# A change to a kernel

A Trainium2 kernel in Tile. Each change is traced through the code before it is run; then its result is given, and at the end why.

## The inputs

From the reference program:

~~~python
kernel_name = 'mk_gnn_resnorm_d4_gnn_r16_0c8bf1'
~~~

The reference program's inputs, by name, type and shape:

~~~text
x: float32 [6250, 256]
src: int32 [106250]
dst: int32 [106250]
edge_weight: float32 [106250]
L0_gnn_weight: float32 [256, 256]
L0_gnn_attn_l: float32 [4, 64]
L0_gnn_attn_r: float32 [4, 64]
L1_gnn_W: float32 [256, 256]
L2_gnn_W1: float32 [256, 256]
L2_gnn_b1: float32 [256]
L2_gnn_W2: float32 [256, 256]
L2_gnn_b2: float32 [256]
L3_gnn_W: float32 [256, 256]
~~~

## The kernel

This version passes the check below. Parts that the changes do not touch are left out, as marked.

~~~python
from contextlib import ExitStack
from itertools import chain
import concourse.bass as bass
import concourse.tile as tile
from concourse import mybir
from concourse.bass import ds
from concourse.masks import make_identity
from concourse._compat import with_exitstack
F32 = mybir.dt.float32
BF = mybir.dt.bfloat16
I32 = mybir.dt.int32
F16 = mybir.dt.float16
U16 = mybir.dt.uint16
AF = mybir.ActivationFunctionType
OP = mybir.AluOpType
# ... lines 16 to 18 left out
PSUM = bass.MemoryType.PSUM
DRAM = bass.MemoryType.DRAM
P = 128
N = 6250
D = 256
E = 106250
NB = 49
NP = NB * P
NE = 831
ETAIL = E - (NE - 1) * P
NG = 7
TR = 119
NS = 880
H, DH = 4, 64
GB = 7
EPS = 1e-5
PAD_NODE = 7680
RC = 4
CW = 416
SC = 8
W = 32
# ... lines 40 to 42 left out
GR = 16
NGR = 392
CAP = 3
TS = CAP + 1
NGP = 416
NGT = NGP * TS // P
LX = 4
KW = NB * GR
ST = 42
KC = 5
PC = 4
BC = 5
PARTS = ((0, 10), (10, 20), (20, NB))
MAXC = 255
RING = 12
# ... lines 58 to 63 stand in the diff
ER = 125
EC = 850
class Graph:
    def __init__(self, ctx, tc):
        self.tc, self.nc = tc, tc.nc
        nc = tc.nc
        self.keep = ctx.enter_context(tc.tile_pool(name="base", bufs=1))
        self.dram = ctx.enter_context(tc.tile_pool(name="bram", bufs=1, space=DRAM))
        self.ident = self.keep.tile([P, P], F32, name="ident")
        make_identity(nc, self.ident)
# ... lines 74 to 86 left out
    def load(self, pool, x, src, dst, edge_weight, w0, attn_l, attn_r):
        nc, V, S, SY = self.nc, self.nc.vector, self.nc.scalar, self.nc.sync
        self.big = big = self.keep.tile([P, NB * P // 2], F32, name="big")
# ... lines 90 to 104 left out
        def copy(to, a):
            S.dma_start(to.rearrange("(p e) -> p e", p=ER), a.rearrange("(p e) -> p e", p=ER))
# ... lines 107 to 109 left out
        self.W0 = self.weight(w0, "W0", SY)
        SY.dma_start(X[:, :LX, :], x[:LX * P, :].rearrange("(b p) d -> p b d", p=P))
        self.AL, self.AR = self.bcast(attn_l, "AL", SY), self.bcast(attn_r, "AR", SY)
# ... lines 113 to 121 left out
    def load_late(self, w1, w2a, b2a, w2b, b2b):
        SY = self.nc.sync
        self.W1, self.W2A, self.W2B = (self.weight(w, n, SY) for w, n in
                                       ((w1, "W1"), (w2a, "W2A"), (w2b, "W2B")))
        self.B2A, self.B2B = self.bcast(b2a, "B2A", SY), self.bcast(b2b, "B2B", SY)
def unfit_edges(g, dst, load):
    tc, nc = g.tc, g.nc
    V, S, T, SY, G = nc.vector, nc.scalar, nc.tensor, nc.sync, nc.gpsimd
    bad_i = g.keep.tile([1, 1], I32, name="bad_i")
    with tc.tile_pool(name="chk", bufs=1) as ck, \
            tc.tile_pool(name="psC", bufs=1, space=PSUM) as ps, tc.manual_schedule():
# ... lines 133 to 141 left out
        ends = ck.tile([TR, 2 * NG + 1], F32, name="ends")
# ... lines 143 to 151 left out
        V.tensor_single_scalar(grp, seq, 4, op=OP.arith_shift_right)
# ... lines 153 to 156 left out
        for i, to in enumerate((fi, la)):
# ... lines 158 to 187 left out
        V.reduce_max(most, over, axis=AX.X)
# ... lines 189 to 207 left out
def sorted_edges(ctx, gr, x, src, dst, edge_weight, w0, attn_l, attn_r, w1, w2a, b2a, w2b, b2b, w3,
                 out):
    tc, nc = gr.tc, gr.nc
    V, S, G, T, SY = nc.vector, nc.scalar, nc.gpsimd, nc.tensor, nc.sync
    ident, cols, ones = gr.ident, gr.cols, gr.ones
    gr.load_late(w1, w2a, b2a, w2b, b2b)
    X, W1, W2A, W2B, B2A, B2B = gr.X, gr.W1, gr.W2A, gr.W2B, gr.B2A, gr.B2B
    HP = gr.XP.bitcast(BF).rearrange("p (b j d) -> p b j d", j=3, d=D)
    epad, wpad = gr.epad, gr.wpad
    keep = ctx.enter_context(tc.tile_pool(name="keep", bufs=1))
    dram = ctx.enter_context(tc.tile_pool(name="dram", bufs=1, space=DRAM))
    rows = ctx.enter_context(tc.tile_pool(name="rows", bufs=2))
# ... lines 220 to 228 left out
    cnt_s = keep.tile([P, NB], F32, name="cnt_s")
    dis1 = keep.tile([P, NB], F32, name="dis1")
    dis2 = keep.tile([P, NB], F32, name="dis2")
    dis3 = keep.tile([P, NB], F32, name="dis3")
    ext = dram.tile([LX * P, D + H], F32, name="ext")
    alt = dram.tile([P * NB, H], F32, name="alt")
    tables = [dram.tile([NP, D], F32, name=f"h{i}") for i in range(3)]
    xs = [dram.tile([NP, D], F32, name=f"x{i}") for i in range(3)]
    adj = dram.tile([NB, P, NP], BF, name="adj")
# ... lines 238 to 240 left out
    def turned(psum, xin, tag="tr", bufs=1):
        pt = psum.tile([P, 2, P], F32, name="tr", tag=tag, bufs=bufs)
        for k in range(2):
            T.transpose(pt[:, k, :], xin[:, k * P:(k + 1) * P], ident)
        xT = rows.tile([P, 2, P], F32, name="xT", bufs=3)
        S.copy(xT, pt)
        return xT
    def times(psum, xT, W, tag="mm", bufs=1):
        ph = psum.tile([P, D], F32, name="mm", tag=tag, bufs=bufs)
        for k in range(2):
            T.matmul(ph, xT[:, k, :], W[:, k, :], start=k == 0, stop=k == 1)
        return ph
    def rsqrt_begin(d, shape):
        s = rows.tile(shape, F32, name="rs", bufs=3)
        S.activation(s, d, AF.Sqrt)
        return s
    def rsqrt_end(y, d, s):
# ... lines 258 to 260 left out
        V.tensor_scalar(s, s, -0.5, 1.5, op0=OP.mult, op1=OP.add)
        V.tensor_mul(y, y, s)
    def rsqrt(y, d, shape):
        rsqrt_end(y, d, rsqrt_begin(d, shape))
    def norm_begin(y, n):
        mv = rows.tile([P, n, 2], F32, name="mv", bufs=3)
        for j in range(n):
            st = rows.tile([P, 6], F32, name="st")
            V.bn_stats(st, y[:, j, :])
# ... lines 270 to 276 stand in the diff
        for j in range(n):
            V.tensor_scalar(to[:, j, :], y[:, j, :], mv[:, j, 0:1], rs[:, j:j + 1],
                            op0=OP.subtract, op1=OP.mult)
    def inverse_root(pool, y, d, least):
        mk = pool.tile([P, NB], F32, name="mk")
        dd = pool.tile([P, NB], F32, name="dd")
        V.tensor_single_scalar(mk, d, 0.0, op=OP.is_gt)
# ... lines 284 to 286 left out
    R = GR + 1
    relT = gr.big[:, :NGT * P // 2].bitcast(BF)
    wT = gr.big[:, NGT * P // 2:NGT * P // 2 + NGT * P]
    sel_b = keep.tile([P, 2 * R - 1], BF, name="sel_b")
# ... lines 291 to 294 left out
    def node_sums(pool, ps, tag, pbufs, htag, bufs, weighted, sums):
        half = NGR * TS // 2
        quar = half // 2
        for c in range(2):
            sl = slice(c * half, (c + 1) * half)
            pc = [ps.tile([R, 512], F32, name="pc", tag=tag, bufs=pbufs) for _ in range(2)]
            for r in range(R):
                oh = pool.tile([P, half], F32 if weighted else BF, name="oh", tag=htag, bufs=bufs)
# ... lines 303 to 305 left out
                else:
                    V.tensor_single_scalar(oh, relT[:, sl], float(r - 1), op=OP.is_equal)
                sel = (sel_f if weighted else sel_b)[:, R - 1 - r:2 * R - 1 - r]
                for h in range(2):
                    T.matmul(pc[h][:, :quar], sel, oh[:, h * quar:(h + 1) * quar], start=r == 0,
                             stop=r == R - 1)
                yield
            for h in range(2):
                V.reduce_sum(sums[:, (2 * c + h) * NGR // 4:(2 * c + h + 1) * NGR // 4],
                             pc[h][:, :quar].rearrange("r (g s) -> r g s", s=TS), axis=AX.X)
            yield
    def by_nodes(ps, tag, bufs, sums, cb, cnt):
        pn = ps.tile([NB, P // GR, R], F32, name="pn", tag=tag, bufs=bufs)
        for j in range(P // GR):
            T.transpose(pn[:, j, :], sums[:, j::P // GR], ident[:R, :R])
        V.tensor_copy(cb, pn[:, :, 1:])
        pb = ps.tile([P, NB], F32, name="pb", tag=tag, bufs=bufs)
        T.transpose(pb, cb.rearrange("b j r -> b (j r)"), ident[:NB, :NB])
        V.tensor_copy(cnt, pb)
    def weigh(bg, ps):
        sums = gr.W0.rearrange("p k d -> p (k d)")[:R, :NGR]
        yield from node_sums(bg, ps, "w", 3, "ok", 2, True, sums)
        by_nodes(ps, "w", 3, sums, gr.AL[:NB, :P].rearrange("b (j r) -> b j r", r=GR), cnt_w)
        yield
        V.tensor_scalar_add(cnt_w, cnt_w, 1.0)
        inverse_root(rows, dis2, cnt_w, 1e-34)
        weighed.append(True)
# ... lines 333 to 349 stand in the diff
            for j0 in range(0, n, 6):
                c = min(6, n - j0)
                _, at = nc.values_load_multi_w_load_instructions(
                    starts[0:1, q0 + j0:q0 + j0 + c], engines=[SPE], min_val=0, max_val=E,
                    skip_runtime_bounds_check_because="a count of edges")
# ... lines 355 to 360 stand in the diff
                            op1=OP.add)
            far = bg.tile([ST * CAP, P], F32, name="far", bufs=1)
            V.tensor_scalar(far[:m], rel[:m], float(GR), 1600.0, op0=OP.is_ge, op1=OP.mult)
            si = bg.tile([ST * CAP, 2, P], I32, name="si", bufs=1)
            V.tensor_single_scalar(si[:m, 0, :], st[:m, 1, :], 7, op=OP.arith_shift_right)
            V.tensor_single_scalar(si[:m, 1, :], st[:m, 1, :], P - 1, op=OP.bitwise_and)
            k3 = bg.tile([ST * CAP, 3, P], F32, name="k3", bufs=1)
            V.tensor_add(k3[:m, 2, :], si[:m, 0, :], far[:m])
            V.tensor_scalar(rel[:m], rel[:m], float(GR), None, op0=OP.min)
            V.scalar_tensor_tensor(k3[:m, 0, :], si[:m, 0, :], float(GR), rel[:m], op0=OP.mult,
                                   op1=OP.add)
# ... lines 372 to 436 stand in the diff
                acc = ps.tile([P, D], F32, name="da", bufs=1)
                for k in range(NB):
                    for j in range(3):
                        T.matmul(acc, AT[:, k, :], HP[:, k, j, :], start=k == 0 and j == 0,
                                 stop=k == NB - 1 and j == 2)
                    if k % SB == SB - 1:
# ... lines 443 to 457 stand in the diff
    built = []
    ident_b = keep.tile([P, P], BF, name="ident_b")
    V.tensor_copy(ident_b, ident)
    one_order = tc.manual_schedule()
    with one_order:
        with tc.tile_pool(name="first", bufs=1) as ft, \
                tc.tile_pool(name="work", bufs=2) as wk, \
                tc.tile_pool(name="psA", bufs=1, space=PSUM) as ps:
            used = [NB * D]
            def room(n):
                used[0] += n
                return gr.XP[:, used[0] - n:used[0]]
            g16 = ft.tile([P, NGP], F32, name="g16")
            G.iota(g16, pattern=[[GR, NGP]], base=0, channel_multiplier=0, allow_small_or_imprecise_dtypes=True)
# ... lines 472 to 474 left out
            G.iota(gi, pattern=[[P // TS * GR, NGT]], base=0, channel_multiplier=GR // TS)
# ... lines 476 to 479 left out
            ones_b = ft.tile([P, 1], BF, name="ones_b")
            V.memset(ones_b, 1.0)
            d0c = ft.tile([P, NG], F32, name="d0c")
            V.tensor_copy(d0c, gr.d_t[:, :, 0])
            lt = room(NG * NGP // 2).bitcast(BF).rearrange("p (k g) -> p k g", k=NG)
# ... lines 485 to 518 left out
            def turned_edges(t, f):
# ... lines 520 to 523 left out
                for k0 in range(0, NG, 4):
                    n = min(4, NG - k0)
                    pt = ps.tile([P, 4, P], F32, name="te", tag="et", bufs=2)
# ... lines 527 to 533 left out
            ahead = {}
            def turn(b):
                if b < NB:
                    ahead[b] = turned(ps, X[:, b, :], tag="tr", bufs=2)
            def attend(b):
                turn(b + 1)
                xT = ahead.pop(b)
                pa = pax[:, b, :] if b < LX else pal[:, b - LX, :]
# ... lines 542 to 571 left out
            def turned_slots(t, to):
                for k0 in range(0, NGT, 4):
                    n = min(4, NGT - k0)
                    pt = ps.tile([P, 4, P], F32, name="ts", tag="et", bufs=2)
# ... lines 576 to 618 left out
            row = ft.tile([1, P], F32, name="row")
# ... lines 620 to 638 left out
            def begin(i):
                z = wk.tile([P, GB, H], F32, name="z")
                V.tensor_add(z, lg.pop(i), xg[i][:, :, D:])
                V.scalar_tensor_tensor(z, z, 0.01, z, op0=OP.mult, op1=OP.max)
                m = wk.tile([P, GB], F32, name="m")
                V.reduce_max(m, z, axis=AX.X)
                V.tensor_sub(z, z, m[:, :, None].to_broadcast([P, GB, H]))
                S.activation(z, z, AF.Exp)
                return z, m
            def middle(i, z, m):
                V.reduce_sum(m, z, axis=AX.X)
                V.reciprocal(m, m)
                V.tensor_mul(z, z, m[:, :, None].to_broadcast([P, GB, H]))
                g = xg.pop(i)[:, :, :D].rearrange("p j (h d) -> p j h d", h=H)
                V.tensor_mul(g, g, z[:, :, :, None].to_broadcast([P, GB, H, DH]))
                tm = wk.tile([P, GB, DH], F32, name="tm")
                V.tensor_add(tm, g[:, :, 0, :], g[:, :, 1, :])
                for h in range(2, H):
                    V.tensor_add(tm, tm, g[:, :, h, :])
# ... lines 658 to 664 stand in the diff
                rsqrt_end(rs[:, :, 0], va, s)
                V.scalar_tensor_tensor(sh[:, :, 0], mv[:, :, 0], -1.0, rs[:, :, 0], op0=OP.mult, op1=OP.mult)
                d = dis1[:, i * GB:(i + 1) * GB]
                V.tensor_mul(rs[:, :, 1], rs[:, :, 0], d)
                V.tensor_mul(sh[:, :, 1], sh[:, :, 0], d)
                for j in range(GB):
                    b = i * GB + j
                    h = wk.tile([P, D], F32, name="h0", bufs=4)
                    S.activation(h, X[:, b, :], AF.Identity, bias=sh[:, j, 1:2], scale=rs[:, j, 1:2])
                    SY.dma_start(tables[0][b * P:(b + 1) * P, :], h)
                for j in range(GB):
                    b = i * GB + j
                    S.activation(X[:, b, :], X[:, b, :], AF.Identity, bias=sh[:, j, 0:1],
                                 scale=rs[:, j, 0:1])
                SY.dma_start(xs[0][i * GB * P:(i + 1) * GB * P, :].rearrange("(b p) d -> p b d", p=P),
# ... lines 680 to 684 left out
            last = None
            for i in range(ng):
                if i + 3 < ng:
                    gather_ext(i + 3)
                if i + 2 < ng:
                    gather_alt(i + 2)
                zm = begin(i)
                if last:
# ... lines 693 to 712 stand in the diff
                oh = hot.tile([P, 2 * Q4, W], F32, name="oh", bufs=3)
                V.tensor_tensor(oh[:, :n, :], cols[:, None, :W].to_broadcast([P, n, W]),
                                e_rel[:, t0:t0 + n, None].to_broadcast([P, n, W]), op=OP.is_equal)
                if weighted:
                    V.tensor_mul(oh[:, :n, :], oh[:, :n, :],
                                 e_w[:, t0:t0 + n, None].to_broadcast([P, n, W]))
                oq = hot.tile([P, 2, WQ], F32, name="oq", bufs=3)
                V.tensor_tensor(oq[:, :nq, :], cols[:, None, :WQ].to_broadcast([P, nq, WQ]),
                                q_rel[:, q0:q0 + nq, None].to_broadcast([P, nq, WQ]), op=OP.is_equal)
                return oh, oq
            def aggregate(layer, table, weighted, sides, finish, nb=NB, first=0):
                hots, at, busy, ready = {0: heads(0, weighted)}, None, [], []
# ... lines 725 to 730 stand in the diff
                    for h in range(2):
                        T.matmul(p2[:, h, :], part[:m, h * P:(h + 1) * P], oq[:m, q % 2, :],
                                 start=True, stop=True)
                    reach = min(NB - 1, REACH + min(b for b in range(NB) if q < DONE[b]))
                    assert FIRST[layer] + reach < begun[0], (layer, q)
                    c = at[q % 8]
                    V.tensor_add(ACT_[:, :, ds(c, WQ)], ACT_[:, :, ds(c, WQ)], p2)
                    ready.extend(b for b in range(nb) if DONE[b] == q + 1)
                for q in range(last):
                    if q % 2 == 0 and q + 2 < last:
                        hots[q // 2 + 1] = heads(q + 2, weighted)
                    for s in sides:
                        s[2] += s[1]
# ... lines 744 to 760 stand in the diff
                        g = gat.tile([P, D], F32, name="g")
                        t = q * Q4 + j
                        G.indirect_dma_start(
                            out=g, out_offset=None, in_=table,
                            in_offset=bass.IndirectOffsetOnAxis(ap=e_srci[:, t:t + 1], axis=0))
                        gs.append(g)
                    p1 = ps.tile([P, D], F32, name="agg", bufs=2)
                    for j in (n - 1, *range(n - 1)):
                        T.matmul(p1[j * W:(j + 1) * W, :], hots[q // 2][0][:, q % 2 * Q4 + j, :], gs[j],
                                 start=True, stop=True)
                    part = hot.tile([P, D], F32, name="part")
                    S.copy(part[:n * W, :], p1[:n * W, :])
# ... lines 773 to 789 stand in the diff
            def sums(o, Wt):
                if o % RING == 0 and o:
                    V.tensor_add(slot(o)[:, :, :WQ], slot(o)[:, :, :WQ], ACT_[:, :, RING * P:])
# ... lines 793 to 799 stand in the diff
                o += RING
# ... lines 801 to 895 stand in the diff
                loads = [(k0, c0, min(BC, b1 - c0)) for b0, b1 in PARTS for k0 in range(0, NB, PC)
                         for c0 in range(b0, b1, BC)]
                ads = []
                def load():
                    if loads:
                        k0, c0, m = loads.pop(0)
                        n = min(PC, NB - k0)
                        ad = adp.tile([P, BC, PC * P], BF, name="ad", bufs=4)
                        SY.dma_start(ad[:, :m, :n * P],
                                     adj[c0:c0 + m, :, k0 * P:(k0 + n) * P].rearrange("b p c -> p b c"))
                        ads.append(ad)
                for _ in range(3):
                    load()
                for b0, b1 in PARTS:
                    first, final = b0 == 0, b1 == NB
                    for i, k0 in enumerate(range(0, NB, PC)):
                        n = min(PC, NB - k0)
                        if not first:
                            pre = adp.tile([P, PC, D], F32, name="pre")
                            SY.dma_start(pre[:, :n, :], l3[i].rearrange("p (k d) -> p k d", d=D)[:, :n, :])
                        if final:
                            xr = gr.big[:, i % 3 * PC * D:(i % 3 + 1) * PC * D].rearrange("p (k d) -> p k d", d=D)
                            SY.dma_start(xr[:, :n, :], xs[2][k0 * P:(k0 + n) * P, :].rearrange(
                                "(k p) d -> p k d", p=P))
                            for k in range(n):
                                V.scalar_tensor_tensor(xr[:, k, :], pre[:, k, :], dis3[:, k0 + k:k0 + k + 1],
                                                       xr[:, k, :], op0=OP.mult, op1=OP.add)
                        acc = ps.tile([P, PC, D], F32, name="acc", bufs=2)
                        for b in range(b0, b1):
                            if (b - b0) % BC == 0:
                                ad = ads.pop(0)
                                load()
                            while b not in split or final and len(split) < NB:
                                yield
                            for k in range(n):
                                for j in range(3):
                                    T.matmul(acc[:, k, :], ad[:, (b - b0) % BC, k * P:(k + 1) * P],
                                             HP[:, b, j, :], start=b == b0 and k % 2 == 0 and j == 0,
                                             stop=b == b1 - 1 and j == 2, skip_group_check=True)
                            yield
                        if first:
                            pre = adp.tile([P, PC, D], F32, name="pre")
                            S.copy(pre[:, :n, :], acc[:, :n, :])
                        elif not final:
                            V.tensor_add(pre[:, :n, :], pre[:, :n, :], acc[:, :n, :])
                        if not final:
                            SY.dma_start(l3[i].rearrange("p (k d) -> p k d", d=D)[:, :n, :], pre[:, :n, :])
                            continue
# ... lines 944 to 950 stand in the diff
                                         xr[:, :m, :])
                        if m < n:
                            SY.dma_start(out[full:, :], xr[:N - full, m, :])
            with tc.tile_pool(name="bg", bufs=2) as bg, \
                    tc.tile_pool(name="psC2", bufs=1, space=PSUM) as pb:
# ... lines 956 to 961 stand in the diff
            with tc.tile_pool(name="adp", bufs=2) as adp, \
                    tc.tile_pool(name="psD", bufs=1, space=PSUM) as pd:
                side = dense(adp, pd)
                aggregate(2, tables[2], True, [(side, 1.7)], finish3)
                for _ in side:
                    pass
@with_exitstack
def any_edges(ctx, gr, x, src, dst, edge_weight, w0, attn_l, attn_r, w1, w2a, b2a, w2b, b2b, w3, out):
    tc, nc = gr.tc, gr.nc
    V, S, G, T, SY = nc.vector, nc.scalar, nc.gpsimd, nc.tensor, nc.sync
    keep = ctx.enter_context(tc.tile_pool(name="keep", bufs=1))
    dram = ctx.enter_context(tc.tile_pool(name="dram", bufs=1, space=DRAM))
    rows = ctx.enter_context(tc.tile_pool(name="rows", bufs=3))
    ident, cols = gr.ident, gr.cols
    gr.load_late(w1, w2a, b2a, w2b, b2b)
    X, W0, W1, W2A, W2B, B2A, B2B = gr.X, gr.W0, gr.W1, gr.W2A, gr.W2B, gr.B2A, gr.B2B
    AL, AR = gr.AL, gr.AR
    full = (NB - 1) * P
    W3R = keep.tile([P, 2, D], F32, name="W3R")
    SY.dma_start(W3R, w3.rearrange("(k p) d -> p k d", p=P))
    W3 = keep.tile([P, 2, D], F32, name="W3")
# ... lines 983 to 988 left out
    cnt_s = keep.tile([P, NB], F32, name="cnt_s")
    dis1 = keep.tile([P, NB], F32, name="dis1")
    dis2 = keep.tile([P, NB], F32, name="dis2")
    dis3 = keep.tile([P, NB], F32, name="dis3")
    ext = dram.tile([NP, D + 8], F32, name="ext")
    alt = dram.tile([NP, H], F32, name="alt")
    tables = [dram.tile([NP, D], F32, name=f"h{i}") for i in range(4)]
# ... lines 996 to 1005 left out
    def matmul_rows(psum, xin, W):
        pt = psum.tile([P, 2, P], F32, name="tr")
        for k in range(2):
            T.transpose(pt[:, k, :], xin[:, k * P:(k + 1) * P], ident)
        xT = rows.tile([P, 2, P], F32, name="xT")
        V.tensor_copy(xT, pt)
        ph = psum.tile([P, D], F32, name="mm")
# ... lines 1013 to 1015 left out
    def layernorm(y, b0, n):
        mv = rows.tile([P, n, 2], F32, name="mv", bufs=2)
# ... lines 1018 to 1021 left out
        va = rows.tile([P, n], F32, name="va", bufs=2)
# ... lines 1023 to 1032 left out
    with tc.tile_pool(name="edges", bufs=1) as ed, \
            tc.tile_pool(name="work", bufs=2) as wk, \
            tc.tile_pool(name="psA", bufs=1, space=PSUM) as ps:
        def turned_edges(t, name):
# ... lines 1037 to 1041 left out
            for g in range(NG):
                pt = ps.tile([P, P], F32, name="tr")
# ... lines 1044 to 1053 left out
        for b in range(NB):
            ph = matmul_rows(ps, X[:, b, :], W0)
# ... lines 1056 to 1103 left out
        def split(f, name):
# ... lines 1105 to 1108 left out
            blk = room(NE)
            V.tensor_copy(blk, k2)
            V.tensor_single_scalar(k2, k, P - 1, op=OP.bitwise_and)
            loc = room(NE)
            V.tensor_copy(loc, k2)
            return blk, loc
        def degrees(blk, loc, weight, cnt, cntw):
            q = 1 if weight is None else 2
            pd = ps.tile([P, q, NB], F32, name="deg")
            for t0 in range(0, NE, RC):
                n = min(RC, NE - t0)
                ol = wk.tile([P, RC, P], F32, name="ol")
                V.tensor_tensor(ol[:, :n, :], cols[:, None, :].to_broadcast([P, n, P]),
                                loc[:, t0:t0 + n, None].to_broadcast([P, n, P]), op=OP.is_equal)
                ob = wk.tile([P, RC, q, NB], F32, name="ob")
# ... lines 1124 to 1134 left out
        def sort(name, blk, cnt, rec, meta, srt, off):
# ... lines 1136 to 1173 left out
            ph = wk.tile([P, NE], I32, name="ki2", bufs=1)
# ... lines 1175 to 1216 left out
    gat = ctx.enter_context(tc.tile_pool(name="gat", bufs=12))
    hot = ctx.enter_context(tc.tile_pool(name="hot", bufs=4))
    ps = ctx.enter_context(tc.tile_pool(name="psB", bufs=2, space=PSUM))
# ... lines 1220 to 1222 left out
        pt = ps.tile([P, 2, P], F32, name="tr")
# ... lines 1224 to 1228 left out
        for s0 in range(0, NS, SC):
# ... lines 1230 to 1250 left out
        ph = matmul_rows(ps, X[:, b, :], W1)
        h = rows.tile([P, D], F32, name="h")
        S.activation(h, ph, AF.Copy, scale=dis1[:, b:b + 1])
# ... lines 1254 to 1262 left out
        ph = matmul_rows(ps, X[:, b, :], W2A)
# ... lines 1264 to 1270 left out
        ph = matmul_rows(ps, h, W2B)
# ... lines 1272 to 1282 left out
        ph = matmul_rows(ps, X[:, b, :], W3)
# ... lines 1284 to 1296 left out
def kernel(**inputs):
# ... lines 1298 to 1302 left out
    for name in _INS:
        a = _np.ascontiguousarray(inputs[name])
        arrays[f"in_{name}_dram"] = a
        args.append(nc.dram_tensor(f"in_{name}_dram", a.shape, mybir.dt.from_np(a.dtype),
                                   kind="ExternalInput").ap())
    args.append(nc.dram_tensor("out_0_dram", (N, D), F32, kind="ExternalOutput").ap())
# ... lines 1309 to 1312 left out
~~~

## The check

Each version is built for the chip and then run in the instruction-level simulator with its race detector on. The run must end, and the outputs must be finite and agree with the reference within bounds. A version can fail by a data race, a semaphore race, a deadlock, NaN or inf, wrong values, a read of memory that it has not written, or a refusal by the build. The simulator fills memory that was never written with NaN and refuses most reads of bytes that still belong to an earlier tile. Tile gives a tile its slot at its first write; tiles of one tag take their slots in the order in which the code first writes them, while other ready work may be reordered; a deadlock over slots is found when the kernel is built. The race detector takes semaphore waits and drains, with what follows from them, as order. Queue order serves between TensorE's matmuls and transposes, except in the row-tile case below; on another engine it does not order a compute instruction's write after an earlier compute instruction's read, whatever the distance. It also counts as data races, when nothing orders them, two engines on one PSUM bank and 32-partition quadrant, reads included; two matmuls from different row tiles of one tiling mode into one bank and quadrant; and two Pool instructions in which different Q7 cores both read or both write the same 16 partitions, the cores being counted from each operand's start partition. A wait on an engine's compute instruction covers its earlier compute instructions. Most reads of SBUF or PSUM bytes last written under another tensor's name are refused, padding included.

## Change 1, to the kernel above

~~~diff
--- before.py
+++ after.py
@@ -58,6 +58,7 @@
 ND = 13
 NS1 = NB - ND
 SB = 7
+LATE = 7
 DONE = [min(NQ, -(-(17 * (b + 1) + 6) // 4)) for b in range(NB)]
 REACH = 2
 FIRST = (0, NS1 + REACH, NS1 + REACH + NB, NS1 + REACH + 2 * NB)
@@ -270,7 +271,7 @@
             V.bn_aggr(mv[:, j, :], st)
         va = rows.tile([P, n], F32, name="va", bufs=3)
         V.tensor_scalar_add(va, mv[:, :, 1], EPS)
-        return mv, va, rsqrt_begin(va, [P, n])
+        return mv, va
     def norm_end(to, y, n, mv, va, s):
         rs = rows.tile([P, n], F32, name="rstd", bufs=2)
         rsqrt_end(rs, va, s)
@@ -333,17 +334,13 @@
         yield
     weighed, parted = [], []
     def build(bg, ps, more, finish_dense):
-        while not weighed:
-            yield
         it = bg.tile([P, KW], F16, name="it", bufs=1)
         G.iota(it, pattern=[[1, KW]], base=0, channel_multiplier=0,
                allow_small_or_imprecise_dtypes=True)
         sg = bg.tile([ST * CAP, 1], F32, name="sg", bufs=1)
         G.iota(sg, pattern=[[0, 1]], base=0, channel_multiplier=1, allow_small_or_imprecise_dtypes=True)
-        key = bg.tile([P, NGR * CAP], F16, name="key", bufs=1)
-        loc = bg.tile([P, NGR * CAP], F16, name="loc", bufs=1)
-        blk = bg.tile([P, NGR * CAP], F16, name="blk", bufs=1)
-        AT = gr.big.bitcast(BF).rearrange("p (k q) -> p k q", q=P)
+        ATs = [bg.tile([P, NB, P], BF, name="AT", bufs=1), gr.big.bitcast(BF).rearrange("p (k q) -> p k q", q=P)]
+        keys = {}
         def stage(q0, n):
             m = n * CAP
             st = bg.tile([ST * CAP, 2, P], I32, name="st", bufs=1)
@@ -355,6 +352,8 @@
                 for j in range(c):
                     SY.dma_start(st[(j0 + j) * CAP:(j0 + j + 1) * CAP, :, :],
                                  epad[:, ds(at[j], CAP * P)].rearrange("a (i p) -> i a p", p=P))
+                yield
+            for _ in range(LATE):
                 yield
             rel = bg.tile([ST * CAP, P], F32, name="rel", bufs=1)
             V.tensor_scalar(rel[:m], st[:m, 0, :], grp[:m, 0:1], float(-GR * q0), op0=OP.subtract,
@@ -372,65 +371,76 @@
             V.tensor_add(k3[:m, 0, :], k3[:m, 0, :], far[:m])
             V.tensor_copy(k3[:m, 1, :], si[:m, 1, :])
             yield
-            for i, t in enumerate((key, loc, blk)):
-                pt = ps.tile([P, P], F32, name="stt", tag="w", bufs=3)
-                T.transpose(pt[:, :m], k3[:m, i, :], ident[:m, :m])
-                V.tensor_copy(t[:, q0 * CAP:q0 * CAP + m], pt[:, :m])
+            kt = bg.tile([P, 3, ST * CAP], F16, name="key")
+            pt = ps.tile([P, 3, ST * CAP], F32, name="stt", tag="w", bufs=3)
+            for i in range(3):
+                T.transpose(pt[:, i, :m], k3[:m, i, :], ident[:m, :m])
+            def keep_keys():
+                V.tensor_copy(kt[:, :, :m], pt[:, :, :m])
+                for j in range(n):
+                    keys[q0 + j] = kt[:, :, j * CAP:(j + 1) * CAP]
+            behind(keep_keys)
             yield
         grp = bg.tile([ST * CAP, 1], F32, name="grp", bufs=1)
         V.memset(grp, 0.0)
-        one = bg.tile([ST * CAP, ST], F32, name="one", bufs=1)
-        edge = bg.tile([ST * CAP, ST], F32, name="edge", bufs=1)
+        k3 = bg.tile([ST * CAP, 3, P], F32, name="k3", bufs=1)
+        one, edge = k3[:, 0, :ST], k3[:, 1, :ST]
         G.iota(edge, pattern=[[CAP, ST]], base=0, channel_multiplier=0,
                allow_small_or_imprecise_dtypes=True)
         V.tensor_scalar(one, edge, sg, None, op0=OP.is_le)
         V.reduce_sum(grp, one, axis=AX.X)
         V.tensor_scalar(grp, grp, -1.0, float(GR), op0=OP.add, op1=OP.mult)
+        V.memset(cnt_s, 1.0)
+        pending = []
+        def behind(empty=None):
+            while pending:
+                pending.pop(0)()
+            if empty:
+                pending.append(empty)
+        order = [*range(NS1 - 2, NB), *range(NS1 - 2)]
         q1 = (NS1 - 2) * P // GR
         stages = [(q, min(ST, q2 - q)) for q0, q2 in ((q1, NGR), (0, q1))
                   for q in range(q0, q2, ST)]
         groups = [q for q0, n in stages for q in range(q0, q0 + n)]
         halves = {q0 + n // 2: k for k, (q0, n) in enumerate(stages)}
         ends = {q0 + n - 1 for q0, n in stages}
-        yield from stage(*stages[0])
-        ahead = iter(())
-        V.memset(cnt_s, 1.0)
         def hots(q):
-            s0 = q * CAP
-            ok = bg.tile([P, CAP, KW], BF, name="ok")
+            key = keys.pop(q)
+            ok = bg.tile([P, CAP, KW + NB], BF, name="ok")
             ol = bg.tile([P, CAP, P], BF, name="olb")
-            ob = bg.tile([P, CAP, NB], BF, name="obb")
-            for t, n, f in ((ol, P, loc), (ob, NB, blk)):
+            for t, n, k in ((ol, P, 1), (ok[:, :, KW:], NB, 2)):
                 V.tensor_tensor(t, it[:, None, :n].to_broadcast([P, CAP, n]),
-                                f[:, s0:s0 + CAP, None].to_broadcast([P, CAP, n]), op=OP.is_equal)
+                                key[:, k, :, None].to_broadcast([P, CAP, n]), op=OP.is_equal)
             for i in range(CAP):
-                V.tensor_scalar(ok[:, i, :], it, key[:, s0 + i:s0 + i + 1], None, op0=OP.is_equal)
-            return ok, ol, ob
-        after = hots(groups[0])
-        for i, q in enumerate(groups):
-            if q in halves and halves[q] + 1 < len(stages):
-                ahead = stage(*stages[halves[q] + 1])
-            next(ahead, None)
-            if q in ends:
-                yield from ahead
-            b, r = divmod(q, P // GR)
-            ok, ol, ob = after
-            after = hots(groups[i + 1]) if i + 1 < NGR else None
-            for h, (c0, c1) in enumerate(((0, 25), (25, NB))):
-                pa = ps.tile([P, 512], F32, name="pa", tag="w", bufs=3)
-                m = (c1 - c0) * GR
-                for j in range(CAP):
-                    T.matmul(pa[:, :m], ol[:, j, :], ok[:, j, c0 * GR:c1 * GR], start=j == 0,
-                             stop=j == CAP - 1, skip_group_check=True)
-                    if h:
-                        T.matmul(pa[:, m:m + NB], ol[:, j, :], ob[:, j, :], start=False,
-                                 stop=j == CAP - 1, skip_group_check=True)
-                S.copy(AT[:, c0:c1, r * GR:(r + 1) * GR], pa[:, :m].rearrange("p (k g) -> p k g", g=GR))
-                if h:
-                    V.tensor_add(cnt_s, cnt_s, pa[:, m:m + NB])
-            yield
-            if r < P // GR - 1:
-                continue
+                V.tensor_scalar(ok[:, i, :KW], it, key[:, 0, i:i + 1], None, op0=OP.is_equal)
+            return ok, ol
+        def count(b, AT):
+            for r in range(P // GR):
+                q = b * P // GR + r
+                if q in halves and halves[q] + 1 < len(stages):
+                    ahead[0] = stage(*stages[halves[q] + 1])
+                next(ahead[0], None)
+                if q in ends:
+                    yield from ahead[0]
+                    behind()
+                ok, ol = after.pop()
+                i = groups.index(q)
+                if i + 1 < NGR:
+                    after.append(hots(groups[i + 1]))
+                for h, (c0, c1) in enumerate(((0, 25), (25, NB))):
+                    pa = ps.tile([P, 512], F32, name="pa", tag="w", bufs=3)
+                    m, c = (c1 - c0) * GR, (KW + NB if h else c1 * GR)
+                    for j in range(CAP):
+                        T.matmul(pa[:, :c - c0 * GR], ol[:, j, :], ok[:, j, c0 * GR:c], start=j == 0,
+                                 stop=j == CAP - 1)
+                    def empty(pa=pa, c0=c0, c1=c1, m=m, h=h):
+                        S.copy(AT[:, c0:c1, r * GR:(r + 1) * GR], pa[:, :m].rearrange("p (k g) -> p k g", g=GR))
+                        if h:
+                            V.tensor_add(cnt_s, cnt_s, pa[:, m:m + NB])
+                    behind(empty)
+                yield
+        def use(b, AT):
+            behind()
             if b >= NS1:
                 while not parted:
                     yield
@@ -443,15 +453,43 @@
                         yield
                 more.append(finish_dense(b, acc))
             V.tensor_add(AT[:, b, :], AT[:, b, :], ident_b)
-            for k0 in range(0, NB, KC):
+            for k0 in sorted(range(0, NB, KC), key=lambda k: k <= b < k + KC):
                 n = min(KC, NB - k0)
                 tp = ps.tile([P, KC, P], BF, name="tp", tag="w", bufs=3)
                 for k in range(n):
                     T.transpose(tp[:, k, :], AT[:, k0 + k, :], ident_b)
-                ac = bg.tile([P, KC, P], BF, name="ac", bufs=3)
-                S.copy(ac[:, :n, :], tp[:, :n, :])
-                SY.dma_start(adj[b, :, k0 * P:(k0 + n) * P], ac[:, :n, :].rearrange("p k q -> p (k q)"))
-                yield
+                def empty(tp=tp, k0=k0, n=n):
+                    ac = bg.tile([P, KC, P], BF, name="ac", bufs=3)
+                    S.copy(ac[:, :n, :], tp[:, :n, :])
+                    SY.dma_start(adj[b, :, k0 * P:(k0 + n) * P], ac[:, :n, :].rearrange("p k q -> p (k q)"))
+                behind(empty)
+                yield
+        first = stage(*stages[0])
+        for _ in range(-(-stages[0][1] // 6)):
+            next(first)
+            yield
+        while not weighed:
+            yield
+        yield from first
+        behind()
+        ahead, after = [iter(())], [hots(groups[0])]
+        last = None
+        for i, b in enumerate(order):
+            AT = ATs[i % 2]
+            steps = use(*last) if last else iter(())
+            share = (17 if last and last[0] >= NS1 else 10) / (P // GR)
+            due = 0.0
+            for _ in count(b, AT):
+                yield
+                due += share
+                while due >= 1:
+                    due -= 1
+                    if next(steps, steps) is None:
+                        yield
+            yield from steps
+            last = b, AT
+        yield from use(*last)
+        behind()
         inverse_root(rows, dis3, cnt_s, 1.0)
         built.append(True)
         yield
@@ -658,7 +696,8 @@
                 Xi = X[:, i * GB:(i + 1) * GB, :]
                 xh = Xi.rearrange("p j (h d) -> p j h d", h=H)
                 V.tensor_add(xh, xh, tm[:, :, None, :].to_broadcast([P, GB, H, DH]))
-                return norm_begin(Xi, GB)
+                mv, va = norm_begin(Xi, GB)
+                return mv, va, rsqrt_begin(va, [P, GB])
             def end(i, mv, va, s):
                 rs = wk.tile([P, GB, 2], F32, name="rstd")
                 sh = wk.tile([P, GB, 2], F32, name="sh")
@@ -693,20 +732,12 @@
                     end(*last)
                 last = i, *middle(i, *zm)
             end(*last)
-        with tc.tile_pool(name="acct", bufs=1) as ap, tc.tile_pool(name="gat", bufs=20) as gat, \
-                tc.tile_pool(name="hot", bufs=2) as hot, \
+        with tc.tile_pool(name="acct", bufs=1) as ap, tc.tile_pool(name="gat", bufs=16) as gat, \
+                tc.tile_pool(name="hot", bufs=2) as hot, tc.tile_pool(name="fin", bufs=2) as fin, \
                 tc.tile_pool(name="psB", bufs=1, space=PSUM) as ps:
             ACT_ = ap.tile([P, 2, RING * P + WQ], F32, name="ACCT")
             V.memset(ACT_, 0.0)
             begun = [RING]
-            W3R = hot.tile([P, 2, D], F32, name="W3R", bufs=1)
-            SY.dma_start(W3R, w3.rearrange("(k p) d -> p k d", p=P))
-            W3 = ap.tile([P, 2, D], F32, name="W3")
-            for k in range(2):
-                pt = ps.tile([P, 2, P], F32, name="w3", tag="ep")
-                for o in range(2):
-                    T.transpose(pt[:, o, :], W3R[:, o, k * P:(k + 1) * P], ident)
-                V.tensor_copy(W3[:, k, :], pt.rearrange("p o q -> p (o q)"))
             def heads(q0, weighted):
                 t0 = q0 * Q4
                 n, nq = min(2 * Q4, NE - t0), min(2, NQ - q0)
@@ -725,6 +756,12 @@
                 late = None
                 last = DONE[nb - 1]
                 sides = [[*s, 0.0] for s in sides]
+                def step(begin):
+                    if more:
+                        busy.append(more.pop(0))
+                    if ready and len(busy) < 2 and begin:
+                        busy.append(finish(ready.pop(0)))
+                    busy[:] = [f for f in busy if next(f, True) is None]
                 def second(q, part, m):
                     p2 = ps.tile([P, 2, WQ], F32, name="agq")
                     oq = hots[q // 2][1]
@@ -744,17 +781,14 @@
                         while s[2] >= 1:
                             next(s[0], None)
                             s[2] -= 1
+                    step(q >= first)
                     if late:
                         second(*late)
                     if q % 8 == 0:
                         _, at = nc.values_load_multi_w_load_instructions(
                             d0[0:1, layer, q:q + 8], engines=[DVE], min_val=0, max_val=RING * P - 1,
                             skip_runtime_bounds_check_because="a node in the ring")
-                    if more:
-                        busy.append(more.pop(0))
-                    if ready and len(busy) < 2 and q >= first:
-                        busy.append(finish(ready.pop(0)))
-                    busy = [f for f in busy if next(f, True) is None]
+                    step(q >= first)
                     n = min(Q4, NE - q * Q4)
                     gs = []
                     for j in range(n):
@@ -773,17 +807,14 @@
                     late = q, part, n * W
                 second(*late)
                 while busy or ready or nb < NB and len(joined) < NB - nb:
-                    if more:
-                        busy.append(more.pop(0))
-                    if ready and len(busy) < 2:
-                        busy.append(finish(ready.pop(0)))
-                    busy = [f for f in busy if next(f, True) is None]
+                    step(True)
                     for s in sides:
                         next(s[0], None)
                 for o in range(FIRST[layer] + nb, FIRST[layer + 1]):
                     if o % RING == 0:
                         V.memset(ACT_[:, :, RING * P:], 0.0)
-                    follow(o, own(o))
+                    for _ in follow(o, own(o)):
+                        pass
             more, joined = [], []
             def slot(o):
                 return ACT_[:, :, o % RING * P:(o % RING + 1) * P]
@@ -793,7 +824,7 @@
                     V.memset(ACT_[:, :, RING * P:], 0.0)
                 return times(ps, slot(o), Wt, tag="ep")
             def fetch(table, b, name):
-                row = rows.tile([P, D], F32, name=name, bufs=3)
+                row = fin.tile([P, D], F32, name=name, bufs=4 if name == "own" else 3)
                 SY.dma_start(row, table[b * P:(b + 1) * P, :])
                 return row
             def own(o):
@@ -801,95 +832,132 @@
                 for l in (1, 2):
                     if FIRST[l] <= o < FIRST[l + 1]:
                         return fetch(tables[l], o - FIRST[l], "own")
-            def follow(o, row):
-                if row is not None:
-                    pt = ps.tile([P, 2, P], F32, name="own", tag="ep")
-                    for k in range(2):
-                        T.transpose(pt[:, k, :], row[:, k * P:(k + 1) * P], ident)
+            def begin(o, pt):
+                if pt is not None:
                     V.tensor_copy(slot(o), pt)
                 elif o + RING < FIRST[1]:
                     V.memset(slot(o), 0.0)
                 assert begun[0] == o + RING
                 begun[0] += 1
-            def leave1(b, y, nb):
-                norm_end(y, y, 1, *nb)
-                SY.dma_start(xs[1][b * P:(b + 1) * P, :], y[:, 0, :])
-                row = rows.tile([P, D], F32, name="row")
-                S.activation(row, y[:, 0, :], AF.Copy, scale=dis2[:, b:b + 1])
-                SY.dma_start(tables[1][b * P:(b + 1) * P, :], row)
+            def turn(row):
+                pt = ps.tile([P, 2, P], F32, name="own", tag="ep")
+                for k in range(2):
+                    T.transpose(pt[:, k, :], row[:, k * P:(k + 1) * P], ident)
+                return pt
+            taken = []
+            def bank():
+                while taken:
+                    yield
+                taken.append(True)
+            def follow(o, row):
+                pt = None
+                if row is not None:
+                    yield from bank()
+                    pt = turn(row)
+                    yield
+                    taken.pop()
+                begin(o, pt)
+            def transposed(y):
+                yield from bank()
+                pt = turn(y)
+                yield
+                xT = rows.tile([P, 2, P], F32, name="xT", bufs=3)
+                S.copy(xT, pt)
+                taken.pop()
+                yield
+                return xT
+            def normalized(y):
+                mv, va = norm_begin(y, 1)
+                yield
+                s = rsqrt_begin(va, [P, 1])
+                yield
+                norm_end(y, y, 1, mv, va, s)
             def in_parts():
                 ahead = [fetch(tables[0], b, "own") for b in range(2)]
-                for b in range(NB):
+                h = None
+                for b in range(NB + 1):
                     if b + 2 < NB:
                         ahead.append(fetch(tables[0], b + 2, "own"))
-                    parts(ahead.pop(0), b)
+                    if b:
+                        parts(h, b - 1)
+                    if b < NB:
+                        h = ahead.pop(0)
+                        S.copy(HP[:, b, 0, :], h)
                     yield
                 parted.append(True)
             def parts(h, b):
-                S.copy(HP[:, b, 0, :], h)
                 V.tensor_sub(h, h, HP[:, b, 0, :])
                 V.tensor_copy(HP[:, b, 1, :], h)
                 V.tensor_sub(HP[:, b, 2, :], h, HP[:, b, 1, :])
+            def rest1(b, ph, xr):
+                y = fin.tile([P, 1, D], F32, name="y", bufs=3)
+                V.scalar_tensor_tensor(y[:, 0, :], ph, dis1[:, b:b + 1], xr, op0=OP.mult, op1=OP.add)
+                taken.pop()
+                yield from normalized(y)
+                SY.dma_start(xs[1][b * P:(b + 1) * P, :], y[:, 0, :])
+                yield
+                row = fin.tile([P, D], F32, name="row")
+                S.activation(row, y[:, 0, :], AF.Copy, scale=dis2[:, b:b + 1])
+                SY.dma_start(tables[1][b * P:(b + 1) * P, :], row)
             def finish1(b):
                 assert weighed
                 xr, o = fetch(xs[0], b, "xr"), own(b)
                 yield
-                y = rows.tile([P, 1, D], F32, name="y")
-                V.scalar_tensor_tensor(y[:, 0, :], sums(b, W1), dis1[:, b:b + 1], xr, op0=OP.mult,
-                                       op1=OP.add)
-                nb = norm_begin(y, 1)
-                yield
-                leave1(b, y, nb)
-                yield
-                follow(b, o)
+                yield from bank()
+                ph = sums(b, W1)
+                yield
+                yield from rest1(b, ph, xr)
+                yield from follow(b, o)
             def finish_dense(b, acc):
                 xr = fetch(xs[0], b, "xr")
-                a = rows.tile([P, D], F32, name="h")
+                a = fin.tile([P, D], F32, name="h")
                 S.copy(a, acc)
                 yield
-                xT = turned(ps, a, tag="ep")
-                yield
-                y = rows.tile([P, 1, D], F32, name="y")
-                V.scalar_tensor_tensor(y[:, 0, :], times(ps, xT, W1, tag="ep"), dis1[:, b:b + 1], xr, op0=OP.mult,
-                                       op1=OP.add)
-                nb = norm_begin(y, 1)
-                yield
-                leave1(b, y, nb)
+                xT = yield from transposed(a)
+                yield from bank()
+                ph = times(ps, xT, W1, tag="ep")
+                yield
+                yield from rest1(b, ph, xr)
                 joined.append(b)
             def finish2(b):
                 o = own(FIRST[1] + b)
                 yield
-                h = rows.tile([P, D], F32, name="h")
-                V.scalar_tensor_tensor(h, sums(FIRST[1] + b, W2A), dis2[:, b:b + 1], B2A, op0=OP.mult, op1=OP.add)
-                row = rows.tile([P, D], F32, name="row")
+                yield from bank()
+                ph = sums(FIRST[1] + b, W2A)
+                yield
+                h = fin.tile([P, D], F32, name="h")
+                V.scalar_tensor_tensor(h, ph, dis2[:, b:b + 1], B2A, op0=OP.mult, op1=OP.add)
+                taken.pop()
+                row = fin.tile([P, D], F32, name="row")
                 V.tensor_scalar(row, h, 0.0, dis2[:, b:b + 1], op0=OP.max, op1=OP.mult)
                 SY.dma_start(tables[2][b * P:(b + 1) * P, :], row)
                 yield
-                follow(FIRST[1] + b, o)
+                yield from follow(FIRST[1] + b, o)
             def finish3(b):
                 assert built
                 xr, o = fetch(xs[1], b, "xr"), own(FIRST[2] + b)
                 yield
-                h = rows.tile([P, D], F32, name="h")
-                V.scalar_tensor_tensor(h, sums(FIRST[2] + b, W2B), dis2[:, b:b + 1], B2B, op0=OP.mult,
-                                       op1=OP.add)
-                y = rows.tile([P, 1, D], F32, name="y")
+                yield from bank()
+                ph = sums(FIRST[2] + b, W2B)
+                yield
+                h = fin.tile([P, D], F32, name="h")
+                V.scalar_tensor_tensor(h, ph, dis2[:, b:b + 1], B2B, op0=OP.mult, op1=OP.add)
+                taken.pop()
+                y = fin.tile([P, 1, D], F32, name="y", bufs=3)
                 V.scalar_tensor_tensor(y[:, 0, :], h, 0.0, xr, op0=OP.max, op1=OP.add)
-                nb = norm_begin(y, 1)
-                yield
-                norm_end(y, y, 1, *nb)
+                yield from normalized(y)
                 SY.dma_start(xs[2][b * P:(b + 1) * P, :], y[:, 0, :])
-                follow(FIRST[2] + b, o)
-                yield
-                xT = turned(ps, y[:, 0, :], tag="ep")
-                yield
-                h = rows.tile([P, D], F32, name="h")
-                S.activation(h, times(ps, xT, W3, tag="ep"), AF.Copy, scale=dis3[:, b:b + 1])
+                yield from follow(FIRST[2] + b, o)
+                xT = yield from transposed(y[:, 0, :])
+                yield from bank()
+                ph = times(ps, xT, W3, tag="ep")
+                yield
+                h = fin.tile([P, D], F32, name="h")
+                S.activation(h, ph, AF.Copy, scale=dis3[:, b:b + 1])
+                taken.pop()
                 S.copy(HP[:, b, 0, :], h)
                 yield
-                V.tensor_sub(h, h, HP[:, b, 0, :])
-                V.tensor_copy(HP[:, b, 1, :], h)
-                V.tensor_sub(HP[:, b, 2, :], h, HP[:, b, 1, :])
+                parts(h, b)
                 split.append(b)
             split = []
             def dense(adp, ps):
@@ -944,7 +1012,8 @@
                         for k in range(n):
                             V.scalar_tensor_tensor(xr[:, k, :], acc[:, k, :], dis3[:, k0 + k:k0 + k + 1],
                                                    xr[:, k, :], op0=OP.mult, op1=OP.add)
-                        norm_end(xr, xr, n, *norm_begin(xr[:, :n, :], n))
+                        mv, va = norm_begin(xr[:, :n, :], n)
+                        norm_end(xr, xr, n, mv, va, rsqrt_begin(va, [P, n]))
                         m = min(n, NB - 1 - k0)
                         if m:
                             SY.dma_start(out[k0 * P:(k0 + m) * P, :].rearrange("(b p) d -> p b d", p=P),
@@ -956,6 +1025,14 @@
                 side = build(bg, pb, more, finish_dense)
                 aggregate(0, tables[0], False, [(chain(weigh(bg, pb), in_parts()), 3.0), (side, 2.75)], finish1,
                           NS1, 14)
+                for o, a in enumerate((gr.AL, gr.AR)):
+                    SY.dma_start(a, w3[o * P:(o + 1) * P, :])
+                W3 = gr.W0
+                for k in range(2):
+                    pt = ps.tile([P, 2, P], F32, name="own", tag="ep")
+                    for o, a in enumerate((gr.AL, gr.AR)):
+                        T.transpose(pt[:, o, :], a[:, k * P:(k + 1) * P], ident)
+                    V.tensor_copy(W3[:, k, :], pt.rearrange("p o q -> p (o q)"))
                 aggregate(1, tables[1], True, [(side, 2.95)], finish2)
                 for _ in side:
                     pass
~~~

### Trace

1. The hunks in order.
 - `LATE = 7` is added. `norm_begin` returns `mv, va` without the Sqrt.
 - `build`: the wait on `weighed` moves down. `key/loc/blk` go, replaced by per-stage `kt` (tag "key", 2 slots). `ATs` is a new bg tile "AT" plus `gr.big`.
 - `stage`: LATE yields, one PSUM tile [P, 3, 126], and a deferred copy `keep_keys`.
 - `k3` is taken early for `one`/`edge`. New `pending`/`behind`, `order`, `count` and `use`, a changed `hots`, then the driver that interleaves them.
 - First phase: `rsqrt_begin` is called at the site. `gat` goes from 20 to 16, pool `fin` is added, W3R/W3 are removed.
 - `aggregate`: `step` runs twice per q, and `follow` becomes a generator.
 - Finishers: a `taken` lock guards tag "ep", and tiles move from `rows` to `fin`.
 - W3 is formed in `gr.W0` from `gr.AL`/`gr.AR` between layers.

2. Early part of `build`. NS1 = 49 - 13 = 36, q1 = 34*8 = 272. Stages are (272,42), (314,42), (356,36), then (0,42) six times up to (210,42), then (252,20). The first stage is advanced ceil(42/6) = 7 times before `weighed`: seven DMA batches, no PSUM, no `gr.big`. The rest runs after `while not weighed`. `grp` is finished from `one`/`edge` before the stage's own `k3` takes the single slot. No conflict with `weigh` is visible.

3. `kt` lifetime. A stage starts at the half point of the previous one: for n = 42, 21 groups remain and it needs 7 + 7 + 2 = 16 advances; `if q in ends: yield from ahead[0]` covers any shortage, and the `behind()` after it issues the copy. Stage s+2's `kt` is written after stage s's last key is popped, so two slots serve. The PSUM tile is 378*4 = 1512 B, within a 2 KiB bank; the last pass's `pa` uses 24*16 + 49 = 433 columns = 1732 B. Both fit.

4. Tag "w" (3 slots). At most one closure is pending, so one undrained tile plus the one just written are live. Three are enough.

5. Which variables does the deferred closure carry? In `count`:
 `def empty(pa=pa, c0=c0, c1=c1, m=m, h=h):` with body `S.copy(AT[:, c0:c1, r * GR:(r + 1) * GR], ...)`.
 `pa, c0, c1, m, h` are bound at definition. `AT` is constant per call. `r` is not a default: it is read from `count`'s frame when the closure runs. The question is whether `r` still has its value then.

6. Run for order[0] = 34, AT = ATs[0], `last` None, so `steps = iter(())`.
 - r = 0, h = 0: matmuls, `behind(empty)` finds nothing pending and stores E00. h = 1: `behind` runs E00 with r = 0, writing AT[:, 0:25, 0:16], and stores E01. Yield.
 - Driver: share 10/8, due 1.25, `next(steps, steps)` on an empty iterator does nothing. E01 stays pending.
 - r = 1: q = 273 is not in `halves` (first half 293), `ahead[0]` is empty, 273 is not in `ends`. h = 0: `behind(empty)` runs E01 now, with r = 1, writing AT[:, 25:49, 16:32] instead of columns 0:16. h = 1 runs E10 correctly and stores E11.
 - r = 2: E11 runs with r = 2, into columns 32:48.
 - Middle, r = 4: E31 lands in columns 64:80, and the one before it in 48:64.
 - r = 7: E61 lands in 112:128. The loop ends with r = 7, E71 pending. It is run by the first `behind()` in `use` with r = 7, overwriting columns 112:128.

7. Could another flush come between the yield and the increment of r? `behind` is called from `stage`, `count`, `use` and the driver. During block 34 no `use` exists, and `stage` is advanced only inside `count` after r has moved. `weigh` and the finishers do not call it. No printed call closes this for block 34. (For later blocks the interleaved `use` steps often flush before the increment, which masks the slip there while steps remain.)

8. Consequence. For b = 34, AT[:, 25:49, 0:16] is written by nobody. ATs[0] is a fresh bg tile, with no memset on any printed line. The next block is 35; `use(34, ATs[0])` starts after the first count yield. 34 < 36, so it skips the dense part and executes `V.tensor_add(AT[:, b, :], AT[:, b, :], ident_b)` over AT[:, 34, 0:128]. Block 34 is in 25:49, so its columns 0:16 are unwritten. The read reaches bytes never written in this tile, or bytes still held under a tile from the first phase. Even if it went through, the transposes of k 25 to 48 would read them as well. The old code wrote AT into `gr.big` with the copy inside the same trip, so r was right there.

9. The `taken` lock. Each holder yields once, then issues its reader and pops without a yield between. The starting rule `len(busy) < 2` prevents a list [b, dense, b+1]. With finishers one step apart, b's follow takes the bank at its step 5 and begins at 6; b+1 reaches its follow at 6, after b in the list. `assert begun[0] == o + RING` holds on the traced orders. At the None boundary (o = 123 then 124) a one-step delay of block 36 still leaves it first in the list.

10. Slots in `fin`. In `in_parts`, b-1, b, b+1 and b+2 are live: four "own" slots. `own(o)` of `finish1` fetches only from o = 26, long after `in_parts` ends (about 37 + 50 advances at 3 per q). `xr`, `y` and `mv` have three, for two finishers and one dense. The counts fit.

11. `W3 = gr.W0`: last used by `weigh` as sums, then overwritten between layers once the finishers are drained; both AL and AR are loaded before their transposes. It is indexed [:, k, :] as `times` needs. The widths of AL and AR are set on left-out lines.

12. Space, bg phase: +12544 (AT) - 7056 + 1512 - 336 + 14336 - 12288 - 8192 = about +520 B. The base total cannot be formed from the printed lines.

13. Ranking. The late-bound `r` is certain on every schedule, because it is settled while the code is generated. Its first effect is the read of AT[:, 34, 0:16] at `use(34)`, before any adjacency result is compared. NaN in the output or wrong values would only be later effects. The forecast is a refused read of unwritten or stale SBUF bytes.

Verdict before the run: it reads memory that it has not written, or goes out of bounds (chance of passing: 4 in 100).

### Result

The version read memory that it had not written, or went out of bounds.

~~~text
RuntimeError: Attempt to read data for sbuf tensor AT_2113 (id: 353) accessed memory that's potentially conflicting with
  - h0_2047 (line 711, id: 341)
~~~

## Trying a fix

Step 8, resting on steps 5 and 6, found this fault. AT_2113 is ATs[0]; its columns 0:16 of blocks 25 to 48 are never written, so the read meets bytes still held by h0_2047, whose tile is numbered 341 and placed at line 711.

~~~diff
--- before.py
+++ after.py
@@ -434,5 +434,5 @@
                         T.matmul(pa[:, :c - c0 * GR], ol[:, j, :], ok[:, j, c0 * GR:c], start=j == 0,
                                  stop=j == CAP - 1)
-                    def empty(pa=pa, c0=c0, c1=c1, m=m, h=h):
+                    def empty(pa=pa, c0=c0, c1=c1, m=m, h=h, r=r):
                         S.copy(AT[:, c0:c1, r * GR:(r + 1) * GR], pa[:, :m].rearrange("p (k g) -> p k g", g=GR))
                         if h:
~~~

Binding r at definition sends each deferred copy to its own 16 columns, so eight trips and two halves cover all of AT before use reads it. The closures in stage and use carry only values that stay fixed or are already bound. No tile, slot or byte is added. The remaining risk is a fault hidden so far: the taken lock's order against the begun assertions, the fin slots, or the space and timing of later layers. Chance of passing: 80 in 100.

The patched version passed the check.

The forecast held: with `r=r` the patched version passed the check, though it was not run on a chip. The patch cures the fault, adds no order and gives up nothing of the change. The cause's "never written" is too wide: those columns are unwritten before `use(34, ...)` reads them, while later blocks that reuse ATs[0] can write them. `keep_keys` and the `empty` in `use` need no such mend. No hunk was tested alone.

## Why change 1 failed

The rule is Python's late binding, seen in the code: a name in a closure that is not a default is looked up when the closure runs. The refusal of bytes under another tile's name is the checker's stated rule. The likely reader is the `V.tensor_add` with `ident_b`. The code shows that a chip would be harmed too: stale bytes and misplaced counts would enter the adjacency. Before the change, `S.copy` ran in the same trip, with the right `r`.

The trace in hindsight. The forecast was right. Steps 5 to 8 decided it. Step 6 is false in "It is run by the first `behind()` in `use`": `use(34, ...)` has not started then, so the r = 7 closure is run by the first `behind(empty)` of `count` for block 35, still with r = 7. Step 9 is false in "issues its reader and pops" for `follow`, which pops and then calls `begin`, with no yield between. Its steps 5 and 6 hold for `finish3`; in `finish1` with a row they are 6 and 7, and in `finish2` with a row 4 and 5. Recounts of the 16 advances, 1512 B, 1732 B and +520 B agree. The pass of the patched version bears out the conclusions of steps 9 to 11 in the simulator. Step 12's total rested on left-out lines.

To carry over. When a change defers an instruction into a closure run on a later loop trip, check that every name in its body either is bound at definition or still has the same value when the closure runs, and trace a block, such as the first here, where no interleaved work flushes it early.
